# A change to a kernel

A Trainium2 kernel in raw Bass. Each change is traced through the code before it is run; then its result is given, and at the end why.

## The inputs

From the reference program:

~~~python
kernel_name = 'mk_xattn_ffn_d1_seqx_r2_2a8f8b'
~~~

The reference program's inputs, by name, type and shape:

~~~text
x: float32 [32, 256, 512]
ctx_1024: float32 [32, 256, 512]
mask_SxS2_bk0: bool [256, 256]
L0_xattn_wq: float32 [512, 512]
L0_xattn_bq: float32 [512]
L0_xattn_wk: float32 [512, 512]
L0_xattn_bk: float32 [512]
L0_xattn_wv: float32 [512, 512]
L0_xattn_bv: float32 [512]
L0_xattn_wo: float32 [512, 512]
L0_xattn_bo: float32 [512]
L0_ffn_w_gate: float32 [512, 8]
L0_ffn_c_fc: float32 [8, 512, 1536]
L0_ffn_c_proj: float32 [8, 768, 512]
~~~

## The kernel

This version passes the check below. Parts that the changes do not touch are left out, as marked.

~~~python
import concourse.bass as bass
from concourse import mybir
F32 = mybir.dt.float32
F32R = mybir.dt.float32r
I32 = mybir.dt.int32
U32 = mybir.dt.uint32
U8 = mybir.dt.uint8
ALU = mybir.AluOpType
ACT = mybir.ActivationFunctionType
X_AXIS = mybir.AxisListType.X
P = 128
BATCH, SEQ, D = 32, 256, 512
HEADS, DK = 16, 32
TILES = SEQ // P
DC = D // P
HPC = P // DK
TOKENS = BATCH * SEQ
EXPERTS, TOP_K, CAPACITY = 8, 2, 2048
# ... lines 19 to 22 left out
CHUNK = 512
CT = CHUNK // P
CHUNKS = CAPACITY // CHUNK
LN_EPS = 1e-5
MASKED = 1e9
OVER = float(1 << 20)
# ... lines 29 to 34 stand in the diff
    eng.wait_ge(sem, value)
def is_step(n, number):
    return isinstance(n, int) and n == number
def settle(eng):
    eng.nop(nofuse=True)
def attention_block(nc, x, ctx_t, mask, w_attn, b_qk, b_v, b_o, w_gate, out, xn2_rows, table):
    from contextlib import ExitStack
    x_rows = x.rearrange("(b t p) d -> b p t d", t=TILES, p=P)
    out_rows = out[0:TOKENS, :].rearrange("(b t p) d -> b p t d", t=TILES, p=P)
    xn2_out = xn2_rows[0:TOKENS, :].rearrange("(b t p) d -> b p t d", t=TILES, p=P)
    with ExitStack() as stack:
        def sb(name, shape, dt=F32):
            return stack.enter_context(nc.sbuf_tensor(name, shape, dt))
        def ps(name, shape):
            return stack.enter_context(nc.psum_tensor(name, shape, F32))
        def sem(name):
# ... lines 51 to 57 stand in the diff
        bias_v = sb("bias_v", [P, D])
        bias_o = sb("bias_o", [P, D])
        mask_u8 = sb("mask_u8", [P, TILES, SEQ], U8)
# ... lines 61 to 63 left out
        before = sb("before", [P, P])
        ones = sb("ones", [P, P])
        expert_ids = sb("expert_ids", [P, EXPERTS])
# ... lines 67 to 93 stand in the diff
        rstd = sb("rstd", [P, 2, TILES])
        logits = sb("logits", [P, TILES, EXPERTS])
# ... lines 96 to 111 left out
        scores_ps = [ps(f"scores_ps{i}", [P, TILES, SEQ]) for i in range(2)]
        probs_t_ps = [ps(f"probs_t_ps{i}", [P, TILES, SEQ]) for i in range(2)]
        attn_ps = [ps(f"attn_ps{i}", [P, 512]) for i in range(2)]
# ... lines 115 to 128 stand in the diff
        ln1_rstd = sem("ln1_rstd")
        xn_ready = sem("xn_ready")
        xt_full = sem("xt_full")
        xt_hi_done = sem("xt_hi_done")
        xt_split = sem("xt_split")
        ct_hi_done = sem("ct_hi_done")
        ct_split = sem("ct_split")
        xbo_ready = sem("xbo_ready")
# ... lines 137 to 144 stand in the diff
        exped = sem("exped")
        inverted = sem("inverted")
        normed = sem("normed")
        turned = sem("turned")
        turned_copied = sem("turned_copied")
        attended = sem("attended")
        at_hi_done = sem("at_hi_done")
        at_split = sem("at_split")
        wo_full = sem("wo_full")
        x2_ready = sem("x2_ready")
        x2_stored = sem("x2_stored")
# ... lines 156 to 160 left out
        xn2_stored = sem("xn2_stored")
        x2t_full = sem("x2t_full")
        x2t_ready = sem("x2t_ready")
        logits_full = sem("logits_full")
# ... lines 165 to 170 left out
        place_used = sem("place_used")
# ... lines 172 to 174 left out
        def steps(eng, step):
            for n in range(-2, LOOPED):
                step(n, n % 2)
            with eng.Fori(LOOPED // 2, (BATCH - 3) // 2) as j:
                step(j * 2 + 1, 1, inner=True)
# ... lines 180 to 186 stand in the diff
            @block.sync
            def _(sp):
                sp.dma_start(wg[:, :, :], w_gate).then_inc(setup_loaded, 16)
                sp.dma_start(bias_qk[:, :, :], b_qk).then_inc(setup_loaded, 16)
# ... lines 191 to 220 stand in the diff
                sp.wait_ge(xn2_stored, 16 * BATCH)
            @block.gpsimd
# ... lines 223 to 229 stand in the diff
                               channel_multiplier=0).then_inc(pool_const, 1)
                nc.gpsimd.memset(half_pow[:, :], -0.5).then_inc(pool_const, 1)
                pool.wait_ge(pool_const, 6)
                nc.gpsimd.affine_select(out=ident[:, :], in_=ident[:, :], compare_op=ALU.not_equal, fill=1.0,
                                        base=0, pattern=[[-1, P]], channel_multiplier=1).then_inc(pool_const, 1)
                nc.gpsimd.affine_select(out=before[:, :], in_=before[:, :], compare_op=ALU.is_ge, fill=1.0,
                                        base=0, pattern=[[-1, P]], channel_multiplier=1).then_inc(pool_const, 1)
# ... lines 237 to 250 left out
                def step(n, p, inner=False):
                    q = 1 - p
                    for s in range(HEADS):
                        g = n * HEADS + s
                        if (s == 0 and has(n, inner, -1)) or (s > 0 and has(n, inner, 0)):
# ... lines 256 to 258 left out
                            for t in range(TILES):
                                last = nc.gpsimd.tensor_scalar(probs[:, r, t, :], probs[:, r, t, :],
                                                               row_inv[:, r, t:t + 1], 1.0, ALU.mult, ALU.mult)
                            last.then_inc(normed, 1)
                        if 1 <= s <= DC and has(n, inner, 2):
# ... lines 264 to 275 stand in the diff
                            root(1, n, ln2_var, ln2_shift, ln2_rstd)
                        if s == 7 and has(n, inner, 0):
# ... lines 278 to 289 stand in the diff
                                pool.wait_ge(defaults_stored, 16 * (EXPERTS + 2))
                            pool.wait_ge(rec_ready, n)
                            settle(pool)
# ... lines 293 to 302 left out
                pool.wait_ge(rec_stored, 16 * TILES * TOP_K * BATCH)
            @block.scalar
            def _(act):
                def step(n, p, inner=False):
                    q = 1 - p
                    heads = has(n, inner, 0)
# ... lines 309 to 317 stand in the diff
                            need(act, wo_full, n * TILES)
                        nc.scalar.copy(at[0][:, slot, :], attn_ps[slot % 2][:, 0:SEQ]).then_inc(at_hi_done, 1)
                    for s in range(HEADS):
                        g = n * HEADS + s
                        if tail if s < LAG else heads:
# ... lines 323 to 329 stand in the diff
                            for t in range(TILES):
                                last = nc.scalar.activation(probs[:, s % 4, t, :], neg_scores[:, s % 2, t, :],
# ... lines 332 to 372 stand in the diff
            @block.vector
            def _(dve):
                nc.vector.memset(ones[:, :], 1.0).then_inc(dve_const, 1)
                nc.vector.memset(members_before[:, :], 0.0).then_inc(dve_const, 1)
                dve.wait_ge(setup_loaded, 80)
                nc.vector.tensor_copy(mask_add[:, :, :], mask_u8[:, :, :]).then_inc(dve_const, 1)
                nc.vector.tensor_scalar(bias_qk[:, 0, :], bias_qk[:, 0, :], -SCALE, None, ALU.mult).then_inc(dve_const, 1)
                dve.wait_ge(dve_const, 4)
# ... lines 381 to 396 left out
                def normalise(which, source, dst, done):
# ... lines 398 to 400 left out
                    last.then_inc(done, 1)
                def step(n, p, inner=False):
                    q = 1 - p
# ... lines 404 to 414 stand in the diff
                                                at[0][:, slot, :].bitcast(F32), ALU.subtract).then_inc(at_split, 1)
                    for s in range(HEADS):
                        g = n * HEADS + s
                        if heads:
                            dve.wait_ge(scored, g + 1)
# ... lines 420 to 427 left out
                        if (s == 0 and tail) or (s > 0 and heads):
                            r = (s - 1) % 4
# ... lines 430 to 443 stand in the diff
                            attn_lo(n * DC + (s - LAG) // HPC - 1, (s - LAG) // HPC - 1)
                        if s in (4, 5) and tail:
                            t = s - 4
# ... lines 447 to 454 stand in the diff
                            settle(dve)
                            need(dve, xn2_ready, n - 1)
                            moments_of(1, ln2_step, (n - 1) * TILES, x2, ln2_var)
                        if s == 7 and tail:
                            dve.wait_ge(ln2_rstd, n)
# ... lines 460 to 471 stand in the diff
                        if s in (11, 13) and proj:
                            t = (s - 11) // 2
# ... lines 474 to 488 stand in the diff
                            for t in range(TILES):
                                nc.vector.max(top[:, t, :], logits[:, t, :]).then_inc(route_step, 1)
                            dve.wait_ge(route_step, base + 2)
                            settle(dve)
                            for t in range(TILES):
                                nc.vector.max_index(top_at[:, t, :], top[:, t, :],
                                                    logits[:, t, :]).then_inc(route_step, 1)
# ... lines 496 to 501 left out
                            for k in range(TOP_K):
                                nc.vector.tensor_tensor(
                                    chosen[:, :, k, :],
                                    expert_ids[:, None, :].to_broadcast([P, TILES, EXPERTS]),
                                    top_id[:, :, k:k + 1].to_broadcast([P, TILES, EXPERTS]),
                                    ALU.is_equal).then_inc(route_step, 1)
# ... lines 508 to 514 stand in the diff
                                                    ALU.add).then_inc(route_step, 1)
# ... lines 516 to 518 left out
                            nc.vector.tensor_tensor(rec[:, :, :, 1].bitcast(F32), weight_exp[:, :, 0:TOP_K],
                                                    weight_inv[:, :, None].to_broadcast([P, TILES, TOP_K]),
                                                    ALU.mult).then_inc(route_step, 1)
                            nc.vector.tensor_copy(rec[:, :, :, 0], tok_ids[:, :, None].to_broadcast(
                                [P, TILES, TOP_K])).then_inc(route_step, 1)
# ... lines 524 to 533 stand in the diff
                                                    ALU.add).then_inc(place_used, 1)
                            for t in range(TILES):
                                if t:
                                    dve.wait_ge(route_step, base + 2)
                                nc.vector.tensor_tensor(members_before[:, :], members_before[:, :], member[:, t, :],
                                                        ALU.add).then_inc(route_step, 1)
                            dve.wait_ge(place_used, n)
                            nc.vector.tensor_tensor(place[:, :, :], place[:, :, :], over[:, :, :],
                                                    ALU.add).then_inc(route_step, 1)
# ... lines 543 to 548 left out
                            nc.vector.tensor_reduce(place_f[:, :, :], place_k[:, :, :, :], X_AXIS,
# ... lines 550 to 555 stand in the diff
                pe.wait_ge(pool_const, 11)
                pe.wait_ge(dve_const, 6)
                pe.wait_ge(setup_loaded, 80)
                def transposed(bank, source, t, done):
                    for c in range(DC):
                        last = nc.tensor.transpose(bank[:, c * P:(c + 1) * P], source[:, t, c * P:(c + 1) * P],
                                                   ident[:, :])
                    last.then_inc(done, 1)
                def columns(bank, i, m, matrix, rhs):
                    first = True
                    for c in range(DC):
                        for a, b in PASSES:
                            last = nc.tensor.matmul(bank[:, i * SEQ:(i + 1) * SEQ],
                                                    w_parts[a][:, matrix, c, m * P:(m + 1) * P], rhs[b][:, c, :],
# ... lines 570 to 584 stand in the diff
                    proj = has(n, inner, 1)
                    tail = has(n, inner, -1)
                    xt_rhs = [part[:, :, :] for part in xt]
                    ct_rhs = [part[:, q, :, :] for part in ct]
# ... lines 589 to 603 stand in the diff
                            need(pe, turned_copied, g - LAG - 1)
                            h = (s - LAG) % HEADS
# ... lines 606 to 611 left out
                        if tail if s <= LAG else heads:
# ... lines 613 to 618 left out
                            if h == 0:
                                pe.wait_ge(v_ready, of * TILES + TILES)
                            for u in range(TILES):
                                last = nc.tensor.matmul(attn_ps[c % 2][r:r + DK, 0:SEQ],
                                                        v[:, par, u, h * DK:(h + 1) * DK],
                                                        probs_t[:, h % 2, u, :],
                                                        start=(u == 0), stop=(u == TILES - 1))
                            last.then_inc(attended, 1)
# ... lines 627 to 703 stand in the diff
    from contextlib import ExitStack
    with ExitStack() as stack:
        def sb(name, shape, dt=F32):
            return stack.enter_context(nc.sbuf_tensor(name, shape, dt))
        def ps(name, shape):
            return stack.enter_context(nc.psum_tensor(name, shape, F32))
        def sem(name):
            return stack.enter_context(nc.semaphore(name))
# ... lines 712 to 720 left out
        xt = [sb("xe_hi", [P, 2, DC, CHUNK], F32R), sb("xe_lo", [P, 2, DC, CHUNK], F32R)]
# ... lines 722 to 741 left out
        xt_hi_done = sem("xe_hi_done")
        xt_split = sem("xe_split")
# ... lines 744 to 756 left out
        with nc.Block() as block:
# ... lines 758 to 819 left out
            def _(act):
# ... lines 821 to 839 left out
                def expert(e, final):
                    for i in range(CHUNKS):
# ... lines 842 to 854 left out
                        for t in range(CT):
# ... lines 856 to 861 left out
                            nc.scalar.activation(y[:, t, :], y_ps[t % 2][:, :], ACT.Copy,
                                                 scale=recs[:, i * CT + t, 1:2].bitcast(F32)).then_inc(y_ready, 1)
# ... lines 864 to 900 left out
            def _(pe):
# ... lines 902 to 912 left out
                def expert(e, final):
                    for i in range(CHUNKS):
                        q = e * CHUNKS + i
                        need(pe, xt_split, q * DC + DC)
                        for m in range(MC):
# ... lines 918 to 924 left out
                            for bank, half in ((a_ps[m % 2], 0), (g_ps[m % 2], GATE)):
                                first = True
                                for c in range(DC):
                                    for a, b in PASSES:
# ... lines 929 to 932 left out
                                        first = False
# ... lines 934 to 950 left out
    xn2_rows = nc.dram_tensor("xn2_rows", [TOKENS + P, D], F32, kind="Internal").ap()
# ... lines 952 to 983 left out
~~~

## The check

Each version is built for the chip and then run in the instruction-level simulator with its race detector on. The run must end, and the outputs must be finite and agree with the reference within bounds. A version can fail by a data race, a semaphore race, a deadlock, NaN or inf, wrong values, a read of memory that it has not written, or a refusal by the build. The simulator fills memory that was never written with NaN and refuses most reads of bytes that still belong to an earlier tile.

## Change 1, to the kernel above

~~~diff
--- before.py
+++ after.py
@@ -29,6 +29,9 @@
 SCALE = float(DK) ** -0.5
 LAG = 3
 PASSES = ((0, 0), (0, 1), (1, 0))
+HALVES = 2
+STACKED = 16 * len(PASSES) * HPC
+W_ORDER = (1, 0, 2, 3)
 def need(eng, sem, value):
     if isinstance(value, int) and value <= 0:
         return
@@ -51,7 +54,6 @@
             return stack.enter_context(nc.semaphore(name))
         w_hi = sb("w_hi", [P, 4, DC, D], F32R)
         w_lo = sb("w_lo", [P, 4, DC, D], F32R)
-        w_raw = sb("w_raw", [P, DC, D])
         w_parts = (w_hi, w_lo)
         wg = sb("wg", [P, DC, EXPERTS])
         bias_qk = sb("bias_qk", [P, 2, DC])
@@ -67,27 +69,30 @@
         list_base = sb("list_base", [P, TILES, EXPERTS])
         half_pow = sb("half_pow", [P, TILES])
         tok_ids = sb("tok_ids", [P, TILES])
-        zeros = sb("zeros", [P, D])
         default_rec = sb("default_rec", [P, SLOTS, 2], I32)
         xin = sb("xin", [P, 2, TILES, D])
         xn = sb("xn", [P, TILES, D])
         xt = [sb("xt_hi", [P, DC, SEQ], F32R), sb("xt_lo", [P, DC, SEQ], F32R)]
         x_bo = sb("x_bo", [P, TILES, D])
-        cin = sb("cin", [P, 2, DC, SEQ])
+        zeros = x_bo[:, 0, :]
+        cin = sb("cin", [P, DC, SEQ])
         ct = [sb("ct_hi", [P, 2, DC, SEQ], F32R), sb("ct_lo", [P, 2, DC, SEQ], F32R)]
-        qt = sb("qt", [P, 2, DC, SEQ])
-        kt = sb("kt", [P, 2, DC, SEQ])
+        qk = [sb("qk_hi", [P, 2, DC, SEQ], F32R), sb("qk_lo", [P, 2, DC, SEQ], F32R)]
+        stacks = [sb(f"{name}_stack", [len(PASSES) * DK, DC, HPC, SEQ], F32R) for name in "qk"]
         v = sb("v", [P, 2, TILES, D])
-        neg_scores = sb("neg_scores", [P, 2, TILES, SEQ])
+        scores_sb = sb("scores_sb", [P, 4, TILES, SEQ])
+        neg_scores = scores_sb[:, 0:2]
+        probs_t = scores_sb[:, 2:4]
         probs = sb("probs", [P, 4, TILES, SEQ])
-        probs_t = sb("probs_t", [P, 2, TILES, SEQ])
         low = sb("low", [P, 4, TILES])
         row_sum = sb("row_sum", [P, 4, TILES])
         row_inv = sb("row_inv", [P, 4, TILES])
         at = [sb("at_hi", [P, DC, SEQ], F32R), sb("at_lo", [P, DC, SEQ], F32R)]
-        x2 = sb("x2", [P, TILES, D])
-        xn2 = sb("xn2", [P, TILES, D])
-        x2t = sb("x2t", [P, DC, SEQ])
+        x2_xn2 = sb("x2_xn2", [P, 2, TILES, D])
+        x2, xn2 = x2_xn2[:, 0], x2_xn2[:, 1]
+        x2t = x2.rearrange("p t (c i) -> p (t c) i", i=SEQ)
+        w_raw = [a.rearrange("p a t (c i) -> p (a t c) i", i=i).rearrange("p (c j) i -> p c (j i)", j=D // i)
+                 for a, i in ((x2_xn2, D), (probs, SEQ), (v, D), (scores_sb, SEQ))]
         stats = sb("stats", [P, 2, TILES, 6])
         moments = sb("moments", [P, 2, TILES, 2])
         shifted = sb("shifted", [P, 2, TILES])
@@ -115,14 +120,14 @@
         bank_a = ps("bank_a", [P, 512])
         bank_b = ps("bank_b", [P, 512])
         setup_loaded = sem("setup_loaded")
-        w_loaded = sem("w_loaded")
+        w_loaded = [sem(f"w_loaded{i}") for i in range(4)]
         w_hi_done = sem("w_hi_done")
         w_split = sem("w_split")
         pool_const = sem("pool_const")
         dve_const = sem("dve_const")
         defaults_stored = sem("defaults_stored")
         x_loaded = [sem(f"x_loaded{i}") for i in range(2)]
-        c_loaded = [sem(f"c_loaded{i}") for i in range(2)]
+        c_loaded = sem("c_loaded")
         ln1_step = sem("ln1_step")
         ln1_var = sem("ln1_var")
         ln1_shift = sem("ln1_shift")
@@ -137,8 +142,10 @@
         q_full = sem("q_full")
         k_full = sem("k_full")
         v_full = sem("v_full")
+        qk_hi_done = [sem(f"{name}_hi_done") for name in "qk"]
         q_ready = sem("q_ready")
         k_ready = sem("k_ready")
+        stacked = [[sem(f"{name}_stacked{half}") for half in range(HALVES)] for name in "qk"]
         v_ready = sem("v_ready")
         scored = sem("scored")
         masked = sem("masked")
@@ -180,7 +187,11 @@
                 step(j * 2 + 2, 0, inner=True)
             for n in range(BATCH - 3, BATCH + 1):
                 step(n, n % 2)
+        X, Y = 0, 1
+        QK_AT = {1: (1, 0, Y), 2: (1, 1, X), 7: (0, 0, X), 9: (0, 1, Y)}
         LOOPED = 3
+        def bank_of(role, p):
+            return (bank_a, bank_b)[(role + p) % 2]
         def has(n, inner, ahead):
             return inner or 0 <= n + ahead < BATCH
         with nc.Block() as block:
@@ -191,30 +202,56 @@
                 sp.dma_start(bias_v[:, :], b_v).then_inc(setup_loaded, 16)
                 sp.dma_start(bias_o[:, :], b_o).then_inc(setup_loaded, 16)
                 sp.dma_start(mask_u8[:, :, :], mask.rearrange("(t p) k -> p t k", p=P)).then_inc(setup_loaded, 16)
-                def load(n, p):
-                    need(sp, ct_split, DC * (n - 1))
-                    sp.dma_start(cin[:, p, :, :], ctx_t[n]).then_inc(c_loaded[p], 16)
+                def load_w(i):
+                    sp.dma_start(w_raw[i], w_attn[W_ORDER[i]]).then_inc(w_loaded[i], 16)
+                def load_c(n):
+                    need(sp, ct_split, n * DC)
+                    settle(sp)
+                    sp.dma_start(cin[:, :, :], ctx_t[n]).then_inc(c_loaded, 16)
+                def load_x(n, p):
                     need(sp, xn_ready, n - 1)
                     need(sp, xbo_ready, n - 1)
+                    settle(sp)
                     sp.dma_start(xin[:, p, :, :], x_rows[n]).then_inc(x_loaded[p], 16)
+                def stack_heads(n, half):
+                    chunks = slice(half * DC // HALVES, (half + 1) * DC // HALVES)
+                    need(sp, scored, (n - 1) * HEADS + (half + 1) * HEADS // HALVES)
+                    settle(sp)
+                    for which, ready in ((1, k_ready), (0, q_ready)):
+                        sp.wait_ge(ready, n * DC + (half + 1) * DC // HALVES)
+                        for r in range(HPC):
+                            for i, parts in enumerate(PASSES):
+                                sp.dma_start(stacks[which][i * DK:(i + 1) * DK, chunks, r, :].bitcast(F32),
+                                             qk[parts[which]][r * DK:(r + 1) * DK, which, chunks, :].bitcast(F32)).then_inc(
+                                                 stacked[which][half], 16)
                 def step(n, p, inner=False):
-                    if has(n, inner, 2):
-                        load(n + 2, p)
                     if is_step(n, -2):
-                        for m in range(4):
-                            need(sp, w_split, m)
-                            sp.dma_start(w_raw[:, :, :], w_attn[m]).then_inc(w_loaded, 16)
+                        load_w(0)
+                        load_c(0)
+                        load_x(0, 0)
+                        for i in range(1, 4):
+                            load_w(i)
+                        load_c(1)
                         sp.wait_ge(pool_const, 8)
                         for e in range(EXPERTS):
                             sp.dma_start(table[e * CAPACITY:(e + 1) * CAPACITY, :].rearrange(
                                 "(p s) r -> p s r", p=P), default_rec[:, :, :]).then_inc(defaults_stored, 16)
-                        sp.dma_start(out[TOKENS:TOKENS + P, :], zeros[:, :]).then_inc(defaults_stored, 16)
-                        sp.dma_start(xn2_rows[TOKENS:TOKENS + P, :], zeros[:, :]).then_inc(defaults_stored, 16)
+                        sp.dma_start(out[TOKENS:TOKENS + P, :], zeros).then_inc(defaults_stored, 16)
+                        sp.dma_start(xn2_rows[TOKENS:TOKENS + P, :], zeros).then_inc(defaults_stored, 16)
+                        return
+                    if has(n, inner, 0):
+                        stack_heads(n, 1)
+                    if has(n, inner, 3):
+                        load_c(n + 3)
                     if has(n, inner, -1):
                         sp.wait_ge(x2_ready, n * TILES)
-                        sp.dma_start(out_rows[n - 1], x2[:, :, :]).then_inc(x2_stored, 16)
+                        sp.dma_start(out_rows[n - 1], x2).then_inc(x2_stored, 16)
                         sp.wait_ge(xn2_ready, n)
-                        sp.dma_start(xn2_out[n - 1], xn2[:, :, :]).then_inc(xn2_stored, 16)
+                        sp.dma_start(xn2_out[n - 1], xn2).then_inc(xn2_stored, 16)
+                    if has(n, inner, 2):
+                        load_x(n + 2, p)
+                    if has(n, inner, 1):
+                        stack_heads(n + 1, 0)
                 steps(sp, step)
                 sp.wait_ge(defaults_stored, 16 * (EXPERTS + 2))
                 sp.wait_ge(x2_stored, 16 * BATCH)
@@ -223,7 +260,7 @@
             def _(pool):
                 nc.gpsimd.memset(ident[:, :], 0.0).then_inc(pool_const, 1)
                 nc.gpsimd.memset(before[:, :], 0.0).then_inc(pool_const, 1)
-                nc.gpsimd.memset(zeros[:, :], 0.0).then_inc(pool_const, 1)
+                nc.gpsimd.memset(zeros, 0.0).then_inc(pool_const, 1)
                 nc.gpsimd.iota(default_rec[:, :, 0], pattern=[[0, SLOTS]], base=TOKENS,
                                channel_multiplier=1).then_inc(pool_const, 1)
                 nc.gpsimd.iota(default_rec[:, :, 1], pattern=[[0, SLOTS]], base=0,
@@ -264,12 +301,12 @@
                             c = s - 1
                             b = n + 2
                             if c == 0:
-                                pool.wait_ge(c_loaded[p], (n - p) * 8 + 32)
+                                pool.wait_ge(c_loaded, n * 16 + 48)
                                 need(pool, v_full, TILES * (n + 1))
                                 settle(pool)
-                            nc.gpsimd.tensor_copy(ct[0][:, p, c, :], cin[:, p, c, :]).then_inc(ct_hi_done, 1)
+                            nc.gpsimd.tensor_copy(ct[0][:, p, c, :], cin[:, c, :]).then_inc(ct_hi_done, 1)
                             pool.wait_ge(ct_hi_done, b * DC + c + 1)
-                            nc.gpsimd.tensor_tensor(ct[1][:, p, c, :], cin[:, p, c, :],
+                            nc.gpsimd.tensor_tensor(ct[1][:, p, c, :], cin[:, c, :],
                                                     ct[0][:, p, c, :].bitcast(F32),
                                                     ALU.subtract).then_inc(ct_split, 1)
                         if s == 6 and has(n, inner, -1):
@@ -278,12 +315,13 @@
                             pool.wait_ge(x_loaded[p], (n - p) * 8 + 16)
                             if is_step(n, 0):
                                 pool.wait_ge(setup_loaded, 80)
+                                pool.wait_ge(defaults_stored, 16 * (EXPERTS + 2))
                             need(pool, x2_ready, n * TILES)
                             settle(pool)
                             for t in range(TILES):
                                 last = nc.gpsimd.tensor_tensor(x_bo[:, t, :], xin[:, p, t, :], bias_o[:, :], ALU.add)
                             last.then_inc(xbo_ready, 1)
-                        if s == 10 and has(n, inner, 2):
+                        if s == 11 and has(n, inner, 2):
                             root(0, n + 3, ln1_var, ln1_shift, ln1_rstd)
                         if s == 15 and has(n, inner, -1):
                             if is_step(n, 1):
@@ -309,9 +347,10 @@
                     proj = has(n, inner, 1)
                     tail = has(n, inner, -1)
                     if is_step(n, -2):
-                        for m in range(4):
-                            act.wait_ge(w_loaded, 16 * (m + 1))
-                            nc.scalar.copy(w_hi[:, m, :, :], w_raw[:, :, :]).then_inc(w_hi_done, 1)
+                        for i, m in enumerate(W_ORDER):
+                            act.wait_ge(w_loaded[i], 16)
+                            nc.scalar.activation(w_hi[:, m, :, :], w_raw[i], ACT.Copy,
+                                                 scale=1.0 if m else -SCALE).then_inc(w_hi_done, 1)
                     def attn_hi(group, slot):
                         act.wait_ge(attended, group * HPC + HPC)
                         if slot == 0:
@@ -323,7 +362,7 @@
                             act.wait_ge(turned, g - LAG + 1)
                             need(act, attended, g - LAG - 1)
                             r = (s - LAG) % 2
-                            nc.scalar.copy(probs_t[:, r, :, :], probs_t_ps[r][:, :, :]).then_inc(turned_copied, 1)
+                            nc.scalar.copy(probs_t[:, r], probs_t_ps[r][:, :, :]).then_inc(turned_copied, 1)
                         if heads:
                             act.wait_ge(masked, g + 1)
                             need(act, turned, g - 3)
@@ -332,41 +371,36 @@
                                                             ACT.Exp, scale=-1.0, bias=low[:, s % 4, t:t + 1],
                                                             accum_out=row_sum[:, s % 4, t:t + 1])
                             last.then_inc(exped, 1)
-                        if s == 0 and proj:
-                            need(act, q_full, (n + 1) * 2)
-                            for t in range(TILES):
-                                act.wait_ge(xt_full, (n + 1) * TILES + t + 1)
-                                bank = (bank_a, bank_b)[t]
-                                nc.scalar.copy(xt[0][:, :, t * P:(t + 1) * P],
-                                               bank[:, :].rearrange("p (c i) -> p c i", c=DC)).then_inc(xt_hi_done, 1)
-                        for which, full, ready, dst, scale, at_slots in (
-                                (1, k_full, k_ready, kt, 1.0, (1, 3)), (0, q_full, q_ready, qt, -SCALE, (7, 9))):
-                            if s in at_slots and proj:
-                                half = at_slots.index(s)
-                                act.wait_ge(full, (n + 1) * 2 + half + 1)
-                                if half == 0:
-                                    need(act, scored, n * HEADS)
-                                if is_step(n, -1):
-                                    act.wait_ge(dve_const, 4)
-                                    act.wait_ge(setup_loaded, 80)
-                                bank = (bank_a, bank_b)[half]
-                                for i in range(2):
-                                    m = half * 2 + i
-                                    nc.scalar.activation(dst[:, q, m, :], bank[:, i * SEQ:(i + 1) * SEQ],
-                                                         ACT.Identity, scale=scale,
-                                                         bias=bias_qk[:, which, m:m + 1]).then_inc(ready, 1)
+                        if s in (0, 3) and proj:
+                            t = s // 3
+                            if t == 0:
+                                need(act, q_full, (n + 1) * 2)
+                            act.wait_ge(xt_full, (n + 1) * TILES + t + 1)
+                            nc.scalar.copy(xt[0][:, :, t * P:(t + 1) * P], bank_of((X, Y)[t], p)[:, :].rearrange(
+                                "p (c i) -> p c i", c=DC)).then_inc(xt_hi_done, 1)
+                        if s in QK_AT and proj:
+                            which, half, role = QK_AT[s]
+                            act.wait_ge((q_full, k_full)[which], (n + 1) * 2 + half + 1)
+                            need(act, stacked[which][half], (n + 1) * STACKED)
+                            if is_step(n, -1):
+                                act.wait_ge(dve_const, 4)
+                                act.wait_ge(setup_loaded, 80)
+                            for i in range(2):
+                                m = half * 2 + i
+                                nc.scalar.activation(qk[0][:, which, m, :],
+                                                     bank_of(role, p)[:, i * SEQ:(i + 1) * SEQ], ACT.Identity,
+                                                     bias=bias_qk[:, which, m:m + 1]).then_inc(qk_hi_done[which], 1)
                         if s == LAG and tail:
                             attn_hi(n * DC - 1, DC - 1)
                         if s > LAG and (s - LAG) % HPC == 0 and heads:
                             attn_hi(n * DC + (s - LAG) // HPC - 1, (s - LAG) // HPC - 1)
-                        if s == 10 and tail:
-                            need(act, logits_full, n - 1)
-                            for t in range(TILES):
-                                act.wait_ge(x2t_full, n * TILES - TILES + t + 1)
-                                bank = (bank_a, bank_b)[t]
-                                nc.scalar.copy(x2t[:, :, t * P:(t + 1) * P],
-                                               bank[:, :].rearrange("p (c i) -> p c i", c=DC)).then_inc(x2t_ready, 1)
-                        if s == 13 and tail:
+                        if s in (9, 11) and tail:
+                            t = (s - 9) // 2
+                            act.wait_ge(x2_stored, n * 16)
+                            act.wait_ge(x2t_full, n * TILES - TILES + t + 1)
+                            nc.scalar.copy(x2t[:, :, t * P:(t + 1) * P], bank_of(X, p)[:, :].rearrange(
+                                "p (c i) -> p c i", c=DC)).then_inc(x2t_ready, 1)
+                        if s == 14 and tail:
                             act.wait_ge(fall_ready, n)
                             nc.scalar.activation(weight_exp[:, :, :], fall[:, :, :], ACT.Exp).then_inc(weight_exped, 1)
                 steps(act, step)
@@ -404,11 +438,14 @@
                     heads = has(n, inner, 0)
                     proj = has(n, inner, 1)
                     tail = has(n, inner, -1)
+                    def split_w(i):
+                        m = W_ORDER[i]
+                        dve.wait_ge(w_hi_done, i + 1)
+                        nc.vector.scalar_tensor_tensor(w_lo[:, m, :, :], w_raw[i], 1.0 if m else -SCALE,
+                                                       w_hi[:, m, :, :].bitcast(F32), ALU.mult,
+                                                       ALU.subtract).then_inc(w_split, 1)
                     if is_step(n, -2):
-                        for m in range(4):
-                            dve.wait_ge(w_hi_done, m + 1)
-                            nc.vector.tensor_tensor(w_lo[:, m, :, :], w_raw[:, :, :], w_hi[:, m, :, :].bitcast(F32),
-                                                    ALU.subtract).then_inc(w_split, 1)
+                        split_w(0)
                     def attn_lo(group, slot):
                         dve.wait_ge(at_hi_done, group + 1)
                         nc.vector.tensor_tensor(at[1][:, slot, :], attn_ps[slot % 2][:, 0:SEQ],
@@ -430,14 +467,22 @@
                             dve.wait_ge(exped, g)
                             need(dve, normed, g - 4)
                             nc.vector.reciprocal(row_inv[:, r, :], row_sum[:, r, :]).then_inc(inverted, 1)
-                        if s == 0 and proj:
-                            for t in range(TILES):
-                                dve.wait_ge(xt_hi_done, (n + 1) * TILES + t + 1)
-                                bank = (bank_a, bank_b)[t]
-                                nc.vector.tensor_tensor(xt[1][:, :, t * P:(t + 1) * P],
-                                                        bank[:, :].rearrange("p (c i) -> p c i", c=DC),
-                                                        xt[0][:, :, t * P:(t + 1) * P].bitcast(F32),
-                                                        ALU.subtract).then_inc(xt_split, 1)
+                        if s in (0, 3) and proj:
+                            t = s // 3
+                            dve.wait_ge(xt_hi_done, (n + 1) * TILES + t + 1)
+                            nc.vector.tensor_tensor(xt[1][:, :, t * P:(t + 1) * P],
+                                                    bank_of((X, Y)[t], p)[:, :].rearrange("p (c i) -> p c i", c=DC),
+                                                    xt[0][:, :, t * P:(t + 1) * P].bitcast(F32),
+                                                    ALU.subtract).then_inc(xt_split, 1)
+                        if s in QK_AT and proj:
+                            which, half, role = QK_AT[s]
+                            dve.wait_ge(qk_hi_done[which], (n + 1) * DC + half * 2 + 2)
+                            for i in range(2):
+                                m = half * 2 + i
+                                nc.vector.scalar_tensor_tensor(
+                                    qk[1][:, which, m, :], bank_of(role, p)[:, i * SEQ:(i + 1) * SEQ],
+                                    bias_qk[:, which, m:m + 1], qk[0][:, which, m, :].bitcast(F32), ALU.add,
+                                    ALU.subtract).then_inc((q_ready, k_ready)[which], 1)
                         if s == LAG and tail:
                             attn_lo(n * DC - 1, DC - 1)
                         if s > LAG and (s - LAG) % HPC == 0 and heads:
@@ -447,8 +492,8 @@
                             dve.wait_ge(wo_full, n * TILES - TILES + t + 1)
                             if t == 0:
                                 dve.wait_ge(xbo_ready, n)
-                                need(dve, x2_stored, (n - 1) * 16)
-                            nc.vector.tensor_tensor(x2[:, t, :], (bank_a, bank_b)[t][:, :], x_bo[:, t, :],
+                                need(dve, logits_full, n - 1)
+                            nc.vector.tensor_tensor(x2[:, t, :], bank_of((X, Y)[t], p)[:, :], x_bo[:, t, :],
                                                     ALU.add).then_inc(x2_ready, 1)
                         if s == 5 and tail:
                             dve.wait_ge(x2_ready, n * TILES)
@@ -460,12 +505,12 @@
                             need(dve, xn2_stored, (n - 1) * 16)
                             need(dve, x2t_full, (n - 1) * TILES)
                             normalise(1, x2, xn2, xn2_ready)
-                        if s == 9 and has(n, inner, 2):
+                        if s == 10 and has(n, inner, 2):
                             dve.wait_ge(x_loaded[p], (n - p) * 8 + 32)
                             settle(dve)
                             need(dve, xn_ready, n + 2)
                             moments_of(0, ln1_step, (n + 2) * TILES, xin[:, p], ln1_var)
-                        if s == 11 and has(n, inner, 2):
+                        if s == 12 and has(n, inner, 2):
                             dve.wait_ge(ln1_rstd, n + 3)
                             need(dve, xt_full, (n + 2) * TILES)
                             normalise(0, xin[:, p], xn, xn_ready)
@@ -474,15 +519,15 @@
                             dve.wait_ge(v_full, (n + 1) * TILES + t + 1)
                             if t == 0:
                                 need(dve, attended, n * HEADS)
-                            nc.vector.tensor_tensor(v[:, q, t, :], bank_a[:, :], bias_v[:, :],
+                            nc.vector.tensor_tensor(v[:, q, t, :], bank_of(Y, p)[:, :], bias_v[:, :],
                                                     ALU.add).then_inc(v_ready, 1)
-                        if s == 12 and tail:
+                        if s == 13 and tail:
                             base = (n - 1) * ROUTE
                             dve.wait_ge(logits_full, n)
                             need(dve, rec_stored, (n - 1) * 16 * TILES * TOP_K)
                             need(dve, route_step, base)
                             need(dve, rec_ready, n - 1)
-                            nc.vector.tensor_copy(logits[:, :, :], bank_b[:, 0:TILES * EXPERTS].rearrange(
+                            nc.vector.tensor_copy(logits[:, :, :], bank_of(X, p)[:, 0:TILES * EXPERTS].rearrange(
                                 "p (t e) -> p t e", e=EXPERTS)).then_inc(logits_copied, 1)
                             dve.wait_ge(logits_copied, n)
                             settle(dve)
@@ -508,7 +553,7 @@
                             dve.wait_ge(route_step, base + 7)
                             nc.vector.tensor_tensor(member[:, :, :], chosen[:, :, 0, :], chosen[:, :, 1, :],
                                                     ALU.add).then_inc(member_ready, 1)
-                        if s == 13 and tail:
+                        if s == 14 and tail:
                             base = (n - 1) * ROUTE + 7
                             dve.wait_ge(weight_exped, n)
                             nc.vector.tensor_reduce(weight_sum[:, :], weight_exp[:, :, :], X_AXIS,
@@ -524,10 +569,10 @@
                             dve.wait_ge(route_step, base + 4)
                             nc.vector.tensor_scalar(tok_ids[:, :], tok_ids[:, :], float(SEQ), None,
                                                     ALU.add).then_inc(route_step, 1)
-                        if s == 14 and tail:
+                        if s == 15 and tail:
                             base = (n - 1) * ROUTE + 12
                             dve.wait_ge(place_full, n)
-                            places = bank_b[:, 0:TILES * EXPERTS].rearrange("p (t e) -> p t e", e=EXPERTS)
+                            places = bank_of(X, p)[:, 0:TILES * EXPERTS].rearrange("p (t e) -> p t e", e=EXPERTS)
                             nc.vector.tensor_scalar(over[:, :, :], places, float(CAPACITY), OVER, ALU.is_ge,
                                                     ALU.mult).then_inc(route_step, 1)
                             nc.vector.tensor_tensor(place[:, :, :], places, list_base[:, :, :],
@@ -550,6 +595,9 @@
                                                     ALU.add).then_inc(place_step, 1)
                             dve.wait_ge(place_step, n * 2)
                             nc.vector.tensor_copy(place_i[:, :, :], place_f[:, :, :]).then_inc(rec_ready, 1)
+                    if is_step(n, -2):
+                        for i in range(1, 4):
+                            split_w(i)
                 steps(dve, step)
             @block.tensor
             def _(pe):
@@ -570,15 +618,16 @@
                                                     start=first, stop=(c == DC - 1 and (a, b) == PASSES[-1]))
                             first = False
                     return last
-                def rows(bank, matrix, lhs, t, done):
-                    first = True
-                    for c in range(DC):
+                def rows(bank, matrix, lhs, t, done, chunks=range(DC)):
+                    first = chunks[0] == 0
+                    for c in chunks:
                         for a, b in PASSES:
                             last = nc.tensor.matmul(bank[:, :], lhs[a][:, c, t * P:(t + 1) * P],
                                                     w_parts[b][:, matrix, c, :],
                                                     start=first, stop=(c == DC - 1 and (a, b) == PASSES[-1]))
                             first = False
-                    last.then_inc(done, 1)
+                    if chunks[-1] == DC - 1:
+                        last.then_inc(done, 1)
                 def step(n, p, inner=False):
                     q = 1 - p
                     heads = has(n, inner, 0)
@@ -589,15 +638,14 @@
                     for s in range(HEADS):
                         g = n * HEADS + s
                         if heads:
-                            if s == 0:
-                                pe.wait_ge(q_ready, n * DC + DC)
-                                pe.wait_ge(k_ready, n * DC + DC)
+                            if s % (HEADS // HALVES) == 0:
+                                for which in range(2):
+                                    pe.wait_ge(stacked[which][s * HALVES // HEADS], (n + 1) * STACKED)
                             need(pe, masked, g - 1)
-                            c, r = s // HPC, (s % HPC) * DK
                             for t in range(TILES):
                                 last = nc.tensor.matmul(scores_ps[s % 2][:, t, :],
-                                                        qt[r:r + DK, p, c, t * P:(t + 1) * P],
-                                                        kt[r:r + DK, p, c, :], start=True, stop=True)
+                                                        stacks[0][:, s // HPC, s % HPC, t * P:(t + 1) * P],
+                                                        stacks[1][:, s // HPC, s % HPC, :], start=True, stop=True)
                             last.then_inc(scored, 1)
                         if tail if s < LAG else heads:
                             pe.wait_ge(normed, g - LAG + 1)
@@ -627,77 +675,85 @@
                         if s == 0 and proj:
                             pe.wait_ge(xn_ready, n + 2)
                             need(pe, v_ready, (n + 1) * TILES)
-                            transposed(bank_a, xn, 0, xt_full)
+                            transposed(bank_of(X, p), xn, 0, xt_full)
+                            if is_step(n, -1):
+                                pe.wait_ge(w_split, 1)
+                            pe.wait_ge(ct_split, (n + 2) * DC)
+                            need(pe, q_ready, (n + 1) * DC)
                             need(pe, place_used, n - 1)
-                            transposed(bank_b, xn, 1, xt_full)
-                        if s in (1, 2, 3) and proj:
-                            if s == 1:
+                            columns(bank_of(Y, p), 0, 0, 1, ct_rhs)
+                        if s == 1 and proj:
+                            columns(bank_of(Y, p), 1, 1, 1, ct_rhs).then_inc(k_full, 1)
+                        if s == 2 and proj:
+                            pe.wait_ge(xt_split, (n + 1) * TILES + 1)
+                            for i in range(2):
+                                last = columns(bank_of(X, p), i, 2 + i, 1, ct_rhs)
+                            last.then_inc(k_full, 1)
+                        if s == 3 and proj:
+                            pe.wait_ge(k_ready, (n + 1) * DC + 2)
+                            transposed(bank_of(Y, p), xn, 1, xt_full)
+                        if s == 4 and tail:
+                            pe.wait_ge(at_split, n * DC)
+                            if proj:
+                                pe.wait_ge(k_ready, (n + 1) * DC + DC)
+                            else:
+                                pe.wait_ge(v_ready, BATCH * TILES)
+                                need(pe, x2_ready, (n - 1) * TILES)
+                            rows(bank_of(X, p), 3, at, 0, wo_full)
+                        if s == 5 and tail:
+                            if proj:
+                                pe.wait_ge(xt_split, (n + 1) * TILES + 2)
+                            else:
+                                pe.wait_ge(place_used, n - 1)
+                            rows(bank_of(Y, p), 3, at, 1, wo_full)
+                        if s in (6, 7, 8, 9) and proj:
+                            m = s - 6
+                            if m == 0:
                                 if is_step(n, -1):
                                     pe.wait_ge(w_split, 4)
-                                pe.wait_ge(ct_split, (n + 2) * DC)
-                                pe.wait_ge(xt_split, (n + 1) * TILES + 1)
-                                columns(bank_a, 0, 0, 1, ct_rhs)
-                                columns(bank_a, 1, 1, 1, ct_rhs).then_inc(k_full, 1)
-                            if s == 2:
                                 pe.wait_ge(xt_split, (n + 1) * TILES + 2)
-                                columns(bank_b, 0, 2, 1, ct_rhs)
-                            if s == 3:
-                                columns(bank_b, 1, 3, 1, ct_rhs).then_inc(k_full, 1)
-                        if s in (4, 5) and tail:
-                            t = s - 4
-                            if t == 0:
-                                pe.wait_ge(at_split, n * DC)
-                            if proj:
-                                pe.wait_ge(k_ready, (n + 1) * DC + 2 * (t + 1))
-                            elif t == 0:
-                                pe.wait_ge(v_ready, BATCH * TILES)
-                                pe.wait_ge(x2t_ready, (n - 1) * TILES)
-                            else:
-                                pe.wait_ge(place_used, n - 1)
-                            rows((bank_a, bank_b)[t], 3, at, t, wo_full)
-                        if s in (6, 7, 8, 9) and proj:
-                            m = s - 6
                             if m % 2 == 0:
                                 if tail:
                                     pe.wait_ge(x2_ready, (n - 1) * TILES + m // 2 + 1)
-                                else:
-                                    pe.wait_ge(k_ready, (n + 1) * DC + m + 2)
-                            last = columns((bank_a, bank_b)[m // 2], m % 2, m, 0, xt_rhs)
+                                elif m == 0:
+                                    pe.wait_ge(k_ready, (n + 1) * DC + DC)
+                            last = columns(bank_of((X, Y)[m // 2], p), m % 2, m, 0, xt_rhs)
                             if m % 2:
                                 last.then_inc(q_full, 1)
-                        if s == 10 and tail:
+                        if s == 9 and tail:
                             pe.wait_ge(xn2_ready, n)
-                            for t in range(TILES):
-                                if proj:
-                                    pe.wait_ge(q_ready, (n + 1) * DC + 2 * (t + 1))
-                                else:
-                                    pe.wait_ge(x2_ready, (n - 1) * TILES + t + 1)
-                                transposed((bank_a, bank_b)[t], xn2, t, x2t_full)
-                        if s in (11, 13) and proj:
-                            t = (s - 11) // 2
-                            if t:
-                                pe.wait_ge(v_ready, (n + 1) * TILES + 1)
-                            elif tail:
-                                pe.wait_ge(x2t_ready, (n - 1) * TILES + 1)
+                            if proj:
+                                pe.wait_ge(q_ready, (n + 1) * DC + 2)
                             else:
-                                pe.wait_ge(q_ready, (n + 1) * DC + 2)
-                            rows(bank_a, 2, [part[:, q] for part in ct], t, v_full)
-                        if s == 12 and tail:
+                                pe.wait_ge(x2_ready, (n - 1) * TILES + 1)
+                            transposed(bank_of(X, p), xn2, 0, x2t_full)
+                        if s == 11 and tail:
+                            pe.wait_ge(x2t_ready, (n - 1) * TILES + 1)
+                            transposed(bank_of(X, p), xn2, 1, x2t_full)
+                        if s == 13 and tail:
                             pe.wait_ge(x2t_ready, n * TILES)
                             for t in range(TILES):
                                 for c in range(DC):
-                                    last = nc.tensor.matmul(bank_b[:, t * EXPERTS:(t + 1) * EXPERTS],
+                                    last = nc.tensor.matmul(bank_of(X, p)[:, t * EXPERTS:(t + 1) * EXPERTS],
                                                             x2t[:, c, t * P:(t + 1) * P], wg[:, c, :],
                                                             start=(c == 0), stop=(c == DC - 1))
                             last.then_inc(logits_full, 1)
-                        if s == 14 and tail:
+                        if s in (10, 11, 12, 13) and proj:
+                            t, half = divmod(s - 10, 2)
+                            if s == 10:
+                                pe.wait_ge(q_ready, (n + 1) * DC + DC)
+                            if s == 12:
+                                pe.wait_ge(v_ready, (n + 1) * TILES + 1)
+                            rows(bank_of(Y, p), 2, [part[:, q] for part in ct], t, v_full,
+                                 range(half * DC // 2, (half + 1) * DC // 2))
+                        if s == 15 and tail:
                             pe.wait_ge(member_ready, n)
                             for t in range(TILES):
                                 terms = [(before, member[:, t, :]), (ones, members_before[:, :])]
                                 terms += [(ones, member[:, u, :]) for u in range(t)]
                                 for i, (a, b) in enumerate(terms):
-                                    last = nc.tensor.matmul(bank_b[:, t * EXPERTS:(t + 1) * EXPERTS], a[:, :], b,
-                                                            start=(i == 0), stop=(i == len(terms) - 1))
+                                    last = nc.tensor.matmul(bank_of(X, p)[:, t * EXPERTS:(t + 1) * EXPERTS], a[:, :],
+                                                            b, start=(i == 0), stop=(i == len(terms) - 1))
                             last.then_inc(place_full, 1)
                 steps(pe, step)
 def expert_block(nc, c_fc, c_proj, out, xn2_rows, table):
~~~

### Trace

1. Hunks in order.
   - Constants `HALVES`, `STACKED` = 16·3·4 = 192, `W_ORDER`.
   - `w_raw` becomes four views of `x2_xn2`, `probs`, `v` and `scores_sb`.
   - `zeros` becomes `x_bo[:, 0, :]`; `x2t` becomes a view of `x2`; `cin` drops to one buffer.
   - `qt`/`kt` become `qk` hi/lo plus `stacks`.
   - Semaphores: `w_loaded` a list, `c_loaded` single, new `qk_hi_done` and `stacked`.
   - `QK_AT` and `bank_of` swap the roles of `bank_a`/`bank_b` each step.
   - SP is rewritten. Pool gets new `c_loaded` values, a `defaults_stored` wait, and one root at s=11.
   - ACT: scaled weights, new slots. DVE: `split_w`, qk low parts, later slots. PE: stacked scores, half-chunk `rows`, reordered projections.

2. Space. In KiB: w_hi and w_lo 64, the two D-wide biases 4, mask_u8 0.5, mask_add taken as 2, three P×P constants 1.5, xin 8, xn 4, xt 8, x_bo 4, cin 4, ct 16, qk 16, stacks 32, v 8, scores_sb 8, probs 8, at 8, x2_xn2 8. That is 204 KiB = 208896 bytes against about 208 KiB, so about 3,900 bytes remain. Visible small tensors (wg 128, default_rec 128, stats 96, low/row_sum/row_inv 96, and the rest) come to about 750 bytes. The hidden small tensors are routing arrays of at most about 128 bytes each. It appears to fit, though the exact total cannot be formed. PSUM stays at eight banks.

3. View shapes. `probs` [P,4,2,256] gives 8×256, then j=2 gives [P,4,512]. `x2_xn2` with i=512 gives [P,4,512] directly. `x2t`: [P,2,512] gives [P,4,256], matching DC=4 and SEQ=256. All merges are contiguous.

4. Do the weight views get overwritten too early? DVE runs `split_w(0)` at the start of step -2 and `split_w(1..3)` at its end. `w_hi_done` covers the ACT reads. `v` is first written by DVE in step -1, after its wait on `v_full`, which PE raises only after its wait for `w_split` 4. `probs` is written by ACT only after `masked` ≥ 1, which DVE raises in step 0. `probs_t` follows `turned`, later still. `x2` waits until step 1. PE waits `w_split` 1 before matrix 1 and 4 at s=6 before matrix 0. `W_ORDER[0]` is 1, so count 1 is the right matrix. The VectorE queue is strict FIFO, as the Trainium skill's PSUM page states, so the `w_split` increments come in order.

5. Start-up on SP. Loads of W0, c0, x0 and W1–3 need no wait. `load_c(1)` waits `ct_split` ≥ 4, which Pool raises in step -2 at s=1..4 after `c_loaded` ≥ -32+48 = 16. In step -1 Pool waits 32, and `load_c(2)` waits 8. Inner n=28 loads batch 31 and n=29 loads none, so the looped `has` stays in range. Each new cin DMA is issued after Pool's previous wait, so `c_loaded` has no ambiguous wait.

6. `zeros` shares x_bo. Pool memsets it and waits `pool_const` 6; SP waits 8 before the stores. The first x_bo write at n=0 has the added `pool.wait_ge(defaults_stored, 16 * (EXPERTS + 2))`. Closed.

7. Stacks. Batch b, half h waits `scored` ≥ (b-1)·16 + 8(h+1), so PE has finished the previous heads that use those chunks. Heads 0–7 use chunks 0–1. The DMAs total 4·3·16 = 192 on each semaphore, and PE waits (n+1)·192, the full total. The partial-count hazard that the DMA page of the Trainium skill describes does not arise: the next batch's DMAs need `scored` for heads after that PE wait, and their `k_ready`/`q_ready` come after ACT's wait on the same total. Rows carry q_hi·k_hi, q_hi·k_lo, q_lo·k_hi, and -SCALE is in W and bias. The operands occupy 96 partitions from 0. Both DMA sides are bitcast to F32, so there is no cast on SP. Whether the builder accepts F32R operands filled that way is not shown.

8. Is `qk` overwritten while a DMA reads it? ACT waits `stacked[which][half]` ≥ (n+1)·192, i.e. batch n copied. DVE's low part follows `qk_hi_done`. For s=2 this needs SP's `stack_heads(n, 1)`, the first action of SP step n, which depends only on step n-1. No cycle. At step 0 SP has finished `stack_heads(0, 0)` after `q_ready` 2.

9. Banks, middle step n=10. X was Y of step 9, last read for v: PE waits `v_ready` 22. Y was X of step 9, last holding places: `place_used` 9.
   - X: xn0, then k half 1 after `xt_split` 23, wo0 after `k_ready` 48, q half 0 after `x2_ready` 19, xn2 tile 0 after `q_ready` 46, tile 1 after `x2t_ready` 19, logits after 20, places after `member_ready` 10.
   - Y: k half 0, xn1 after `k_ready` 46, wo1 after `xt_split` 24, q half 1 after `x2_ready` 20, v after `q_ready` 48, second v after `v_ready` 23.
   Every reuse follows the last reader. ACT and DVE read one bank in turn through the hi-done semaphores.

10. Edge steps. At n=0 no places exist yet; step -1 left q half 0 in the new Y, and `need(pe, q_ready, (n + 1) * DC)` = 4 covers it. At n=-1 and n=0 without a tail, s=6 uses `k_ready` and `xt_split`. At n=31 wo0 waits `v_ready` 64; wo1 waits `place_used` 30. At n=32 they wait `x2_ready` 62 and `place_used` 31. Closed on both ends.

11. Can x2t destroy x2 while SP or DVE needs it? ACT at s=9 waits `x2_stored` n·16, and x2t_full follows `xn2_ready`, so normalise has read x2. The removed DVE wait on `x2_stored` is reached through ACT, then PE, then `logits_full` n-1 before the next x2 write. SP reaches the x2 store after `load_c(n+3)`, needing only Pool s=4.

12. Slot shifts for deadlock. DVE moments at 10, Pool root at 11, DVE normalise at 12: in order. Logits go PE 13 to DVE 13; fall goes to ACT 14 and DVE 14; member goes to PE 15, then DVE 15, and rec to Pool 15. `load_x(n+2)` waits for x_bo at Pool s=7, before DVE s=10. The split v accumulation starts with `chunks[0] == 0` and increments only on the last half; X-bank work between touches another bank.

13. Operands: the qk `scalar_tensor_tensor` takes one PSUM tensor, one SBUF tensor and a pointer scalar, all from partition 0. ACT.Copy with a float scale is a plain immediate. Accuracy loses only the lo·lo term.

14. Nothing certain was found. The riskiest new access is ACT's x2t write over x2, closed by `act.wait_ge(x2_stored, n * 16)` with `x2t_full`; the residue is tight SBUF and a builder rule on F32R. The forecast is a pass.

Verdict before the run: it passes the check (chance of passing: 80 in 100).

### Result

The version passed the check.

## Why change 1 passed

A near version failed with a data race:

~~~text
PsumBankConflict: PSUM bank conflict (core 0): DVE READ(bank_a) and the earlier Activation READ(bank_a) both use PSUM bank 6, partitions 0-31, and nothing orders them: the earlier instruction is Activation instruction #7 and engine DVE is only synchronized with Activation instructions through #6.
Prior Instruction I-1699 : ACT Activation out=[dt.float32r@qk_hi_set+1280:[[2048, 128], [1, 256]]] in=[dt.float32@bank_a_set+256:[[512, 128], [1, 256]], dt.float32@bias_qk_set+5:[[8, 128], [1, 1]], 1, 0] func=ActivationFunctionType.Identity  update:S[k_hi_done]++1
[cut]
~~~

From that version to this one:

~~~diff
--- before.py
+++ after.py
@@ -477,7 +477,7 @@
                         if s in QK_AT and proj:
                             which, half, role = QK_AT[s]
+                            dve.wait_ge(qk_hi_done[which], (n + 1) * DC + half * 2 + 2)
                             for i in range(2):
                                 m = half * 2 + i
-                                dve.wait_ge(qk_hi_done[which], (n + 1) * DC + m + 1)
                                 nc.vector.scalar_tensor_tensor(
                                     qk[1][:, which, m, :], bank_of(role, p)[:, i * SEQ:(i + 1) * SEQ],
~~~

The easiest place to break is the new `QK_AT` read. ACT and DVE now both read one PSUM bank that holds two column blocks.

ACT raises `qk_hi_done[which]` once per block. The printed `dve.wait_ge(qk_hi_done[which], (n + 1) * DC + half * 2 + 2)` asks for both blocks of that half: at n=-1, 2 for half 0 and 4 for half 1. DVE's first subtract therefore follows ACT's last read.

The near version waited for `(n + 1) * DC + m + 1` inside the loop, so for m=0 at n=-1 a count of 1 was enough. DVE could then read columns 0–255 while ACT read columns 256–511.

The message fits. ACT's output offset 1280 = 1024 + 256 and bias offset 5 = 4 + 1 give which=1, m=1. With role Y and p=1, `bank_of` gives `bank_a`. DVE is ordered only through ACT instruction #6, and the clash is with #7. The DVE side is likely the m=0 subtract; its instruction is cut.

The rule is in the message and on the Trainium skill's PSUM page: two engines collide in one bank and quadrant even with both reading, at disjoint columns. A collision on a chip was not run here.

The trace in hindsight. The forecast was right. The deciding step is 9: "ACT and DVE read one bank in turn through the hi-done semaphores". That holds, but the step gave no wait value and did not test whether one block's count would do, which is the near version's fault. The value is 2 per half: 46 and 48 at n=10.

Step 14 named the x2t write over x2 as riskiest. That access is closed as stated: the wait `act.wait_ge(x2_stored, n * 16)` stands before it.

The SBUF sum in step 2, 208896 bytes, recounts, but takes `mask_add` and `ident` from left-out lines and does not include the small tensors. The pass settles that the build had room and, with step 7's doubt, that F32R operands filled through F32 bitcasts were accepted.

To carry over. When a change makes a second engine read a PSUM bank that another engine reads in several column blocks, check that its wait counts the first engine's last read of the whole bank, not only the block it needs.
